# A change to a kernel

A Trainium2 kernel in Tile for eight cores. Each change is traced through the code before it is run; then its result is given, and at the end why.

## The inputs

From the reference program:

~~~python
kernel_name = 'mk_adj_preln_d2_adj_r2_103d2d'
_drawn_inputs = setup_float32
def setup_float32(seed: int=0):
    np.random.seed(seed)
    _w = jnp.asarray
    def _rec_inputs():
        import jax
        import jax.numpy as jnp
        _gk = jax.random.key(0)
        x = -0.000929 + 1 * jax.random.normal(jax.random.fold_in(_gk, 1), (4096, 128), jnp.float32)
        _w = (1.0 + jnp.arange(4096, dtype=jnp.float32)) ** (-0.5)
        _w = _w / _w.mean()
        _pij = jnp.clip(0.000976562 * _w[:, None] * _w[None, :], 0.0, 1.0)
        _a = jax.random.uniform(jax.random.fold_in(_gk, 2), (4096, 4096)) < _pij
        _a = jnp.logical_or(_a, jnp.eye(4096, dtype=bool))
        _af = _a.astype(jnp.float32)
        adj = _af
        return (x, adj)
    x, adj = _rec_inputs()
    def _L0_gnn_setup():
        import jax, jax.numpy as jnp
        import numpy as np
        N = 4096
        D = 128
        EDGE_P = 0.005
        key = jax.random.key(0)
        kx, ka, kb = jax.random.split(key, 3)
        x = jax.random.normal(kx, (N, D), dtype=jnp.float32)
        adj = (jax.random.uniform(ka, (N, N)) < EDGE_P).astype(jnp.float32)
        adj = jnp.maximum(adj, jnp.eye(N, dtype=jnp.float32))
        beta = jax.random.uniform(kb, (1,), dtype=jnp.float32)
        return {'x': x, 'adj': adj, 'beta': beta}
    _L0_gnn_all = _L0_gnn_setup()
    _L0_gnn_in = {k: v for k, v in _L0_gnn_all.items() if k in ('beta',)}
    del _L0_gnn_all
    def _L1_gnn_setup():
        import jax, jax.numpy as jnp
        import numpy as np
        key = jax.random.key(0)
        k1, k2, k3, k4 = jax.random.split(key, 4)
        n, in_dim, out_dim = (8192, 128, 128)
        h = jax.random.normal(k1, (n, in_dim), dtype=jnp.float32)
        adj = jax.random.uniform(k2, (n, n), dtype=jnp.float32)
        W_self = jax.random.normal(k3, (in_dim, out_dim), dtype=jnp.float32) * (1.0 / np.sqrt(in_dim))
        W_neigh = jax.random.normal(k4, (in_dim, out_dim), dtype=jnp.float32) * (1.0 / np.sqrt(in_dim))
        return {'h': h, 'adj': adj, 'W_self': W_self, 'W_neigh': W_neigh}
    _L1_gnn_all = _L1_gnn_setup()
    _L1_gnn_in = {k: v for k, v in _L1_gnn_all.items() if k in ('W_self', 'W_neigh')}
    del _L1_gnn_all
    return {'x': x, 'adj': adj, 'L0_gnn_beta': _L0_gnn_in['beta'], 'L1_gnn_W_self': _L1_gnn_in['W_self'], 'L1_gnn_W_neigh': _L1_gnn_in['W_neigh']}
def setup_float32(seed=0):
    import zlib
    import numpy as np
    out = dict(_drawn_inputs(seed))
    spreads = {}
    factors = {}
    for name, (base, spread) in spreads.items():
        noise = np.random.default_rng([zlib.crc32(name.encode()), seed]).standard_normal(out[name].shape)
        drawn = base * np.exp(spread * noise) if base else spread * noise
        out[name] = jnp.asarray(drawn.astype(out[name].dtype))
    for name, factor in factors.items():
        out[name] = (out[name] * factor).astype(out[name].dtype)
    return out
def setup_inputs():
    return {k: jnp.asarray(v).astype(jnp.bfloat16) for k, v in setup_float32(0).items()}
~~~

## The kernel

This version passes the check below.

~~~python
from concourse import mybir
import concourse.bass as bass
from concourse.masks import make_identity
A = mybir.ActivationFunctionType
O = mybir.AluOpType
BF = mybir.dt.bfloat16
F32 = mybir.dt.float32
def input_shard_spec():
    return {}
def kernel(tc, ins, outs):
    nc = tc.nc
    x, adj, beta = ins["x"], ins["adj"], ins["L0_gnn_beta"]
    wself, wneigh = ins["L1_gnn_W_self"], ins["L1_gnn_W_neigh"]
    out = outs[0]
    groups = [list(range(8))]
    pid = nc.sync.partition_id()
    xv = x.rearrange("(kq r b j two) d -> kq r j b (two d)", kq=4, r=8, b=2, j=32, two=2)
    av = adj.rearrange("(kp r b j two) (kq c) -> b two kq r j kp c", kp=4, r=8, b=2, j=32, two=2, kq=4)
    ov = out.rearrange("(kq r b j two) d -> b kq j r (two d)", kq=4, r=8, b=2, j=32, two=2)
    with tc.sbuf_pool(name="const", bufs=1) as cp, \
            tc.sbuf_pool(name="work", bufs=2) as wp, \
            tc.sbuf_pool(name="ee", bufs=3) as ep, \
            tc.psum_pool(name="psS", bufs=2) as psS, \
            tc.psum_pool(name="psA", bufs=2) as psA, \
            tc.psum_pool(name="psT", bufs=2) as psT:
        xo = cp.tile([128, 4, 128], BF, name="xo")
        for kq in range(4):
            nc.sync.dma_start(
                out=xo[kq * 32:(kq + 1) * 32].rearrange("p (b t) d -> p b (t d)", b=2),
                in_=xv[kq, bass.ds(pid, 1)].rearrange("r j b e -> (r j) b e"))
        ident = cp.tile([128, 128], BF, name="ident")
        make_identity(nc, ident[:])
        ws = cp.tile([128, 128], BF, name="ws")
        wn = cp.tile([128, 128], BF, name="wn")
        bt = cp.tile([128, 1], BF, name="bt")
        nc.scalar.dma_start(out=bt[:], in_=beta[:].partition_broadcast(128))
        nc.scalar.dma_start(out=ws[:], in_=wself[:, :])
        nc.scalar.dma_start(out=wn[:], in_=wneigh[:, :])
        btf = cp.tile([128, 1], F32, name="btf")
        nc.vector.tensor_copy(btf[:], bt[:])
        araw = [cp.tile([128, 4, 1024], BF, name=f"araw{s}") for s in range(4)]
        aT = [cp.tile([128, 16, 128, 2], BF, name=f"aT{s}") for s in range(4)]
        for s in range(4):
            for kq in range(4):
                nc.sync.dma_start(
                    out=araw[s][kq * 32:(kq + 1) * 32],
                    in_=av[s // 2, s % 2, kq, bass.ds(pid, 1)].rearrange("r j kp c -> (r j) kp c"))
        mine_h = cp.tile([128, 4, 130], BF, name="mine_h")
        mine_t = cp.tile([128, 512], BF, name="mine_t")
        hq = cp.tile([128, 512], BF, name="hq")
        every_h = cp.tile([128, 8, 4, 130], BF, name="every_h")
        every_t = cp.tile([128, 8, 512], BF, name="every_t")
        mine_g = [cp.tile([128, 130], BF, name=f"mine_g{s}") for s in range(4)]
        every_g = [cp.tile([128, 8, 130], BF, name=f"every_g{s}") for s in range(4)]
        mine_f = [cp.tile([128, 2, 128], BF, name=f"mine_f{b}") for b in range(2)]
        every_f = [cp.tile([128, 8, 256], BF, name=f"every_f{b}") for b in range(2)]
        nc.gpsimd.memset(mine_h[:, :, 128:130], 1.0)
        for s in range(4):
            nc.gpsimd.memset(mine_g[s][:, 128:130], 1.0)
        neghalf = cp.tile([128, 8], F32, name="neghalf")
        nc.gpsimd.memset(neghalf[:], -0.5)
        with tc.collective(replica_groups=groups, sems=8,
                           shared_outs=[every_h[:], every_t[:]] + [g[:] for g in every_g]
                           + [f[:] for f in every_f]) as cc:
            st = cp.tile([128, 4, 6], F32, name="st")
            mv = cp.tile([128, 4, 2], F32, name="mv")
            z0 = cp.tile([128, 4, 128], BF, name="z0")
            sq = cp.tile([128, 4, 128], BF, name="sq")
            vs = cp.tile([128, 8], F32, name="vs")
            s2 = cp.tile([128, 4], F32, name="s2")
            pw = cp.tile([128, 8], F32, name="pw")
            for s in range(4):
                nc.vector.bn_stats(st[:, s, :], xo[:, s, :])
                nc.vector.bn_aggr(mv[:, s, :], st[:, s, :])
                nc.vector.tensor_scalar(z0[:, s, :], xo[:, s, :], mv[:, s, 0:1], 0.0, op0=O.subtract, op1=O.max)
                nc.scalar.activation(sq[:, s, :], z0[:, s, :], A.Square, accum_out=s2[:, s:s + 1])
            nc.vector.tensor_scalar(vs[:, 0:4], mv[:, :, 1], 1e-5, None, op0=O.add)
            nc.vector.scalar_tensor_tensor(vs[:, 4:8], vs[:, 0:4], 1e-7, s2[:], op0=O.mult, op1=O.add)
            nc.gpsimd.tensor_tensor(pw[:], vs[:], neghalf[:], op=O.pow)
            hn = cp.tile([128, 4, 128], BF, name="hn")
            tp = psT.tile([128, 512], BF, name="tp", tag="misc")
            for s in range(4):
                nc.vector.tensor_scalar(hn[:, s, :], z0[:, s, :], pw[:, 4 + s:5 + s], None, op0=O.mult)
                nc.tensor.transpose(tp[:, s * 128:(s + 1) * 128], hn[:, s, :], ident[:])
            nc.vector.tensor_copy(mine_t[:], tp[:])
            nc.scalar.activation(hq[:], tp[:], A.Copy, scale=btf[:, 0:1])
            cc.remote_dma_broadcast_einops(every_t[:], mine_t[:], remote_sem=cc.sems[0], repeat="R p f -> S p R f")
            cc.wait_inc(cc.sems[0], 16, acquire=[every_t[:]])
            for s in range(4):
                nc.vector.tensor_scalar(mine_h[:, s, 0:128], z0[:, s, :], pw[:, s:s + 1], None, op0=O.mult)
            cc.remote_dma_broadcast_einops(every_h[:], mine_h[:], remote_sem=cc.sems[1], repeat="R p s f -> S p R s f")
            cc.wait_inc(cc.sems[1], 16, acquire=[every_h[:]])
            base = [cp.tile([128, 128], F32, name=f"base{s}") for s in range(4)]
            for s in range(4):
                nc.vector.transpose(
                    aT[s][:].rearrange("p m q t -> p m (q t)").bitcast(F32).rearrange("p m (kp j) -> p kp m j", j=32),
                    araw[s][:].bitcast(F32).rearrange("p kp (m c) -> p kp m c", c=32))
                acc = psA.tile([128, 129], F32, name="acc", tag="acc")
                for c in range(4):
                    sp = psS.tile([128, 4, 2, 128], F32, name="sp", tag="sp")
                    for mm in range(4):
                        m = c * 4 + mm
                        for par in range(2):
                            kt = m * 2 + par
                            r, sl = kt // 4, kt % 4
                            nc.tensor.matmul(sp[:, mm, par, :], every_t[:, r, sl * 128:(sl + 1) * 128],
                                             hq[:, s * 128:(s + 1) * 128], start=True, stop=True)
                    e = ep.tile([128, 4, 128, 2], BF, name="e", tag="e")
                    nc.scalar.activation(e[:].rearrange("p m q t -> p m t q"), sp[:], A.Exp)
                    pt = ep.tile([128, 4, 128, 2], BF, name="pt", tag="pt")
                    nc.vector.tensor_tensor(pt[:], e[:], aT[s][:, c * 4:(c + 1) * 4], op=O.mult)
                    for mm in range(4):
                        m = c * 4 + mm
                        for par in range(2):
                            kt = m * 2 + par
                            r, sl = kt // 4, kt % 4
                            nc.tensor.matmul(acc[:], pt[:, mm, :, par], every_h[:, r, sl, 0:129],
                                             start=(kt == 0), stop=(kt == 31))
                ri = wp.tile([128, 1], F32, name="ri", tag="ri")
                nc.vector.reciprocal(ri[:], acc[:, 128:129])
                x1 = wp.tile([128, 128], F32, name="x1", tag="x1")
                nc.vector.scalar_tensor_tensor(x1[:], acc[:, 0:128], ri[:, 0:1], xo[:, s, :], op0=O.mult, op1=O.add)
                st1 = wp.tile([128, 6], F32, name="st1", tag="st1")
                mv1 = wp.tile([128, 2], F32, name="mv1", tag="mv1")
                nc.vector.bn_stats(st1[:], x1[:])
                nc.vector.bn_aggr(mv1[:], st1[:])
                z1 = wp.tile([128, 128], BF, name="z1", tag="z1")
                nc.vector.tensor_scalar(z1[:], x1[:], mv1[:, 0:1], 0.0, op0=O.subtract, op1=O.max)
                v1 = wp.tile([128, 1], F32, name="v1", tag="v1")
                rs = wp.tile([128, 1], F32, name="rs", tag="rs")
                nc.vector.tensor_scalar(v1[:], mv1[:, 1:2], 1e-5, None, op0=O.add)
                nc.gpsimd.tensor_tensor(rs[:], v1[:], neghalf[:, 0:1], op=O.pow)
                tp1 = psT.tile([128, 128], BF, name="tp1", tag="misc")
                nc.tensor.transpose(tp1[:], z1[:], ident[:])
                z1t = wp.tile([128, 128], BF, name="z1t", tag="z1t")
                nc.vector.tensor_copy(z1t[:], tp1[:])
                gp = psT.tile([128, 256], F32, name="gp", tag="misc")
                nc.tensor.matmul(gp[:, 0:128], z1t[:], wn[:], start=True, stop=True)
                nc.tensor.matmul(gp[:, 128:256], z1t[:], ws[:], start=True, stop=True)
                nc.vector.tensor_scalar(mine_g[s][:, 0:128], gp[:, 0:128], rs[:, 0:1], None, op0=O.mult)
                cc.remote_dma_broadcast_einops(every_g[s][:], mine_g[s][:], remote_sem=cc.sems[2 + s],
                                               repeat="R p f -> S p R f")
                cc.wait_inc(cc.sems[2 + s], 16, acquire=[every_g[s][:]])
                nc.vector.scalar_tensor_tensor(base[s][:], gp[:, 128:256], rs[:, 0:1], x1[:], op0=O.mult, op1=O.add)
            a2 = [psS.tile([128, 2, 512], F32, name="a2", tag="sp") for _ in range(2)]
            for sl in range(4):
                for s in range(4):
                    for r in range(8):
                        kt = r * 4 + sl
                        nc.tensor.matmul(a2[s // 2][:, s % 2, 0:129], aT[s][:, kt // 2, :, kt % 2],
                                         every_g[sl][:, r, 0:129], start=(sl == 0 and r == 0),
                                         stop=(sl == 3 and r == 7))
            for s in range(4):
                rd = wp.tile([128, 1], F32, name="rd", tag="rd")
                ap = a2[s // 2][:, s % 2, :]
                nc.vector.tensor_scalar(rd[:], ap[:, 128:129], 1.0, None, op0=O.max)
                nc.vector.reciprocal(rd[:], rd[:])
                nc.vector.scalar_tensor_tensor(mine_f[s // 2][:, s % 2, :], ap[:, 0:128], rd[:, 0:1], base[s][:],
                                               op0=O.mult, op1=O.add)
            for b in range(2):
                cc.remote_dma_broadcast_einops(every_f[b][:], mine_f[b][:].rearrange("p t d -> p (t d)"),
                                               remote_sem=cc.sems[6 + b], repeat="R p f -> S p R f")
                cc.wait_inc(cc.sems[6 + b], 16, acquire=[every_f[b][:]])
            for b in range(2):
                for kq in range(4):
                    nc.sync.dma_start(out=ov[b, kq], in_=every_f[b][kq * 32:(kq + 1) * 32])
~~~

## The check

Each version is built for the chip and then run in the instruction-level simulator with its race detector on. The run must end, and the outputs must be finite and agree with the reference within bounds. A version can fail by a data race, a semaphore race, a deadlock, NaN or inf, wrong values, a read of memory that it has not written, or a refusal by the build. The simulator fills memory that was never written with NaN and refuses most reads of bytes that still belong to an earlier tile. Tile gives a tile its slot at its first write; tiles of one tag take their slots in the order in which the code first writes them, while other ready work may be reordered; a deadlock over slots is found when the kernel is built.

## Change 1, to the kernel above

~~~diff
--- before.py
+++ after.py
@@ -3,8 +3,10 @@
 from concourse.masks import make_identity
 A = mybir.ActivationFunctionType
 O = mybir.AluOpType
+E = mybir.EngineType
 BF = mybir.dt.bfloat16
 F32 = mybir.dt.float32
+POOL_CHUNKS = (1, 4, 6, 9, 11)
 def input_shard_spec():
     return {}
 def kernel(tc, ins, outs):
@@ -14,111 +16,152 @@
     out = outs[0]
     groups = [list(range(8))]
     pid = nc.sync.partition_id()
-    xv = x.rearrange("(kq r b j two) d -> kq r j b (two d)", kq=4, r=8, b=2, j=32, two=2)
-    av = adj.rearrange("(kp r b j two) (kq c) -> b two kq r j kp c", kp=4, r=8, b=2, j=32, two=2, kq=4)
-    ov = out.rearrange("(kq r b j two) d -> b kq j r (two d)", kq=4, r=8, b=2, j=32, two=2)
+    xv = x.rearrange("(p r s) d -> r p s d", r=8, s=4)
+    av = adj.rearrange("(kp j r s) (kq c) -> s r kq j kp c", kp=4, j=32, r=8, s=4, kq=4)
+    ov = out.rearrange("(p r b t) d -> b p r (t d)", r=8, b=2, t=2)
     with tc.sbuf_pool(name="const", bufs=1) as cp, \
             tc.sbuf_pool(name="work", bufs=2) as wp, \
-            tc.sbuf_pool(name="ee", bufs=3) as ep, \
+            tc.sbuf_pool(name="ee", bufs=6) as ep, \
             tc.psum_pool(name="psS", bufs=2) as psS, \
-            tc.psum_pool(name="psA", bufs=2) as psA, \
-            tc.psum_pool(name="psT", bufs=2) as psT:
-        xo = cp.tile([128, 4, 128], BF, name="xo")
-        for kq in range(4):
-            nc.sync.dma_start(
-                out=xo[kq * 32:(kq + 1) * 32].rearrange("p (b t) d -> p b (t d)", b=2),
-                in_=xv[kq, bass.ds(pid, 1)].rearrange("r j b e -> (r j) b e"))
-        ident = cp.tile([128, 128], BF, name="ident")
-        make_identity(nc, ident[:])
-        ws = cp.tile([128, 128], BF, name="ws")
-        wn = cp.tile([128, 128], BF, name="wn")
-        bt = cp.tile([128, 1], BF, name="bt")
-        nc.scalar.dma_start(out=bt[:], in_=beta[:].partition_broadcast(128))
-        nc.scalar.dma_start(out=ws[:], in_=wself[:, :])
-        nc.scalar.dma_start(out=wn[:], in_=wneigh[:, :])
-        btf = cp.tile([128, 1], F32, name="btf")
-        nc.vector.tensor_copy(btf[:], bt[:])
-        araw = [cp.tile([128, 4, 1024], BF, name=f"araw{s}") for s in range(4)]
-        aT = [cp.tile([128, 16, 128, 2], BF, name=f"aT{s}") for s in range(4)]
-        for s in range(4):
-            for kq in range(4):
-                nc.sync.dma_start(
+            tc.psum_pool(name="psA", bufs=1) as psA, \
+            tc.psum_pool(name="psT", bufs=1) as psT, \
+            tc.psum_pool(name="psL", bufs=1) as psL:
+        def ct(shape, dt, name):
+            return cp.tile(shape, dt, name=name)
+        xo = ct([128, 4, 128], BF, "xo")
+        ident = ct([128, 128], BF, "ident")
+        ws, wn = ct([128, 128], BF, "ws"), ct([128, 128], BF, "wn")
+        bt, btf = ct([128, 1], BF, "bt"), ct([128, 1], F32, "btf")
+        araw = [ct([128, 4, 1024], BF, f"araw{s}") for s in range(4)]
+        aT = [ct([128, 2, 8, 128, 2], BF, f"aT{s}") for s in range(4)]
+        mine_h = ct([128, 4, 130], BF, "mine_h")
+        mine_t = [ct([128, 2, 128], BF, f"mine_t{b}") for b in range(2)]
+        hq = ct([128, 4, 128], BF, "hq")
+        every_h = ct([128, 8, 4, 130], BF, "every_h")
+        every_t = [ct([128, 8, 2, 128], BF, f"every_t{b}") for b in range(2)]
+        mine_g = [ct([128, 130], BF, f"mine_g{s}") for s in range(4)]
+        every_g = [ct([128, 8, 130], BF, f"every_g{s}") for s in range(4)]
+        mine_f = [ct([128, 2, 128], BF, f"mine_f{b}") for b in range(2)]
+        every_f = [ct([128, 8, 256], BF, f"every_f{b}") for b in range(2)]
+        st = ct([128, 4, 6], F32, "st")
+        mv = ct([128, 4, 2], F32, "mv")
+        z0 = ct([128, 4, 128], BF, "z0")
+        sq = ct([128, 4, 128], BF, "sq")
+        s2 = ct([128, 4], F32, "s2")
+        rn = ct([128, 4], F32, "rn")
+        rh = ct([128, 4], F32, "rh")
+        hn = ct([128, 4, 128], BF, "hn")
+        junk = ct([128, 512], BF, "junk")
+        tiny, neghalf = ct([128, 2], F32, "tiny"), ct([128, 1], F32, "neghalf")
+        je = ct([128, 1], F32, "je")
+        with tc.collective(replica_groups=groups, sems=9,
+                           shared_outs=[every_h[:]] + [t[:] for t in every_t] + [g[:] for g in every_g]
+                           + [f[:] for f in every_f]) as cc, \
+                tc.manual_schedule(engines={E.PE, E.Activation, E.DVE, E.Pool, E.SP}):
+            def bcast(dst, src, k, pat):
+                cc.remote_dma_broadcast_einops(dst[:], src[:], remote_sem=cc.sems[k], repeat=pat)
+                cc.wait_inc(cc.sems[k], 16, acquire=[dst[:]])
+            def load_adj(s):
+                return [nc.sync.dma_start(
                     out=araw[s][kq * 32:(kq + 1) * 32],
-                    in_=av[s // 2, s % 2, kq, bass.ds(pid, 1)].rearrange("r j kp c -> (r j) kp c"))
-        mine_h = cp.tile([128, 4, 130], BF, name="mine_h")
-        mine_t = cp.tile([128, 512], BF, name="mine_t")
-        hq = cp.tile([128, 512], BF, name="hq")
-        every_h = cp.tile([128, 8, 4, 130], BF, name="every_h")
-        every_t = cp.tile([128, 8, 512], BF, name="every_t")
-        mine_g = [cp.tile([128, 130], BF, name=f"mine_g{s}") for s in range(4)]
-        every_g = [cp.tile([128, 8, 130], BF, name=f"every_g{s}") for s in range(4)]
-        mine_f = [cp.tile([128, 2, 128], BF, name=f"mine_f{b}") for b in range(2)]
-        every_f = [cp.tile([128, 8, 256], BF, name=f"every_f{b}") for b in range(2)]
-        nc.gpsimd.memset(mine_h[:, :, 128:130], 1.0)
-        for s in range(4):
-            nc.gpsimd.memset(mine_g[s][:, 128:130], 1.0)
-        neghalf = cp.tile([128, 8], F32, name="neghalf")
-        nc.gpsimd.memset(neghalf[:], -0.5)
-        with tc.collective(replica_groups=groups, sems=8,
-                           shared_outs=[every_h[:], every_t[:]] + [g[:] for g in every_g]
-                           + [f[:] for f in every_f]) as cc:
-            st = cp.tile([128, 4, 6], F32, name="st")
-            mv = cp.tile([128, 4, 2], F32, name="mv")
-            z0 = cp.tile([128, 4, 128], BF, name="z0")
-            sq = cp.tile([128, 4, 128], BF, name="sq")
-            vs = cp.tile([128, 8], F32, name="vs")
-            s2 = cp.tile([128, 4], F32, name="s2")
-            pw = cp.tile([128, 8], F32, name="pw")
-            for s in range(4):
+                    in_=av[s, bass.ds(pid, 1), kq].rearrange("r j kp c -> (r j) kp c")) for kq in range(4)]
+            nc.scalar.dma_start(out=bt[:], in_=beta[:].partition_broadcast(128))
+            nc.sync.dma_start(out=xo[:], in_=xv[bass.ds(pid, 1)].rearrange("r p s d -> (r p) s d"))
+            load_adj(0)
+            make_identity(nc, ident[:])
+            nc.vector.memset(junk[:], 0.0)
+            nc.vector.memset(je[:], 0.0)
+            nc.scalar.activation(je[:], je[:], A.Sqrt)
+            nc.gpsimd.memset(tiny[:, 0:1], 1e-12)
+            nc.gpsimd.memset(tiny[:, 1:2], 1e-5)
+            nc.gpsimd.memset(neghalf[:], -0.5)
+            nc.gpsimd.memset(mine_h[:, :, 128:130], 1.0)
+            for s in range(4):
+                nc.gpsimd.memset(mine_g[s][:, 128:130], 1.0)
+            nc.vector.tensor_copy(btf[:], bt[:])
+            warm = psS.tile([128, 2, 512], F32, name="warm", tag="sp")
+            for i in range(8):
+                nc.tensor.matmul(warm[:, i % 2, :], junk[:, 0:128], junk[:], start=True, stop=True)
+            def stats(s):
                 nc.vector.bn_stats(st[:, s, :], xo[:, s, :])
                 nc.vector.bn_aggr(mv[:, s, :], st[:, s, :])
                 nc.vector.tensor_scalar(z0[:, s, :], xo[:, s, :], mv[:, s, 0:1], 0.0, op0=O.subtract, op1=O.max)
                 nc.scalar.activation(sq[:, s, :], z0[:, s, :], A.Square, accum_out=s2[:, s:s + 1])
-            nc.vector.tensor_scalar(vs[:, 0:4], mv[:, :, 1], 1e-5, None, op0=O.add)
-            nc.vector.scalar_tensor_tensor(vs[:, 4:8], vs[:, 0:4], 1e-7, s2[:], op0=O.mult, op1=O.add)
-            nc.gpsimd.tensor_tensor(pw[:], vs[:], neghalf[:], op=O.pow)
-            hn = cp.tile([128, 4, 128], BF, name="hn")
-            tp = psT.tile([128, 512], BF, name="tp", tag="misc")
-            for s in range(4):
-                nc.vector.tensor_scalar(hn[:, s, :], z0[:, s, :], pw[:, 4 + s:5 + s], None, op0=O.mult)
-                nc.tensor.transpose(tp[:, s * 128:(s + 1) * 128], hn[:, s, :], ident[:])
-            nc.vector.tensor_copy(mine_t[:], tp[:])
-            nc.scalar.activation(hq[:], tp[:], A.Copy, scale=btf[:, 0:1])
-            cc.remote_dma_broadcast_einops(every_t[:], mine_t[:], remote_sem=cc.sems[0], repeat="R p f -> S p R f")
-            cc.wait_inc(cc.sems[0], 16, acquire=[every_t[:]])
-            for s in range(4):
-                nc.vector.tensor_scalar(mine_h[:, s, 0:128], z0[:, s, :], pw[:, s:s + 1], None, op0=O.mult)
-            cc.remote_dma_broadcast_einops(every_h[:], mine_h[:], remote_sem=cc.sems[1], repeat="R p s f -> S p R s f")
-            cc.wait_inc(cc.sems[1], 16, acquire=[every_h[:]])
-            base = [cp.tile([128, 128], F32, name=f"base{s}") for s in range(4)]
-            for s in range(4):
+            def normed(b):
+                sl = slice(2 * b, 2 * b + 2)
+                nc.vector.scalar_tensor_tensor(rn[:, sl], mv[:, sl, 1], 1e-7, s2[:, sl], op0=O.mult, op1=O.add)
+                nc.scalar.activation(rn[:, sl], rn[:, sl], A.Sqrt, bias=tiny[:, 0:1])
+                nc.vector.reciprocal(rn[:, sl], rn[:, sl])
+                tp = psT.tile([128, 2, 128], BF, name="tp", tag="misc")
+                for t in range(2):
+                    s = 2 * b + t
+                    nc.vector.tensor_scalar(hn[:, s, :], z0[:, s, :], rn[:, s:s + 1], None, op0=O.mult)
+                    nc.tensor.transpose(tp[:, t], hn[:, s, :], ident[:])
+                nc.vector.tensor_copy(mine_t[b][:], tp[:])
+                last = nc.scalar.activation(hq[:, sl], tp[:], A.Copy, scale=btf[:, 0:1])
+                bcast(every_t[b], mine_t[b], b, "R p t f -> S p R t f")
+                return last
+            stats(0)
+            stats(1)
+            stats(2)
+            normed(0)
+            stats(3)
+            normed(1)
+            nc.scalar.activation(rh[:], mv[:, :, 1], A.Sqrt, bias=tiny[:, 1:2])
+            nc.vector.reciprocal(rh[:], rh[:])
+            nc.scalar.activation(je[:], je[:], A.Exp)
+            for s in range(4):
+                h_last = nc.vector.tensor_scalar(mine_h[:, s, 0:128], z0[:, s, :], rh[:, s:s + 1], None, op0=O.mult)
+            bcast(every_h, mine_h, 2, "R p s f -> S p R s f")
+            first = True
+            for s in range(1, 4):
+                for ins_ in load_adj(s):
+                    if first:
+                        tc.add_manual_dep(ins_.ins, h_last.ins.name, mybir.DependencyInfo(mybir.DependencyClass.Sync, mybir.DependencyReason.DATA), reason="order of loads")
+                        first = False
+                if s == 1:
+                    nc.sync.dma_start(out=wn[:], in_=wneigh[:, :])
+                    nc.sync.dma_start(out=ws[:], in_=wself[:, :])
+            def T(s, kp):
                 nc.vector.transpose(
-                    aT[s][:].rearrange("p m q t -> p m (q t)").bitcast(F32).rearrange("p m (kp j) -> p kp m j", j=32),
-                    araw[s][:].bitcast(F32).rearrange("p kp (m c) -> p kp m c", c=32))
-                acc = psA.tile([128, 129], F32, name="acc", tag="acc")
-                for c in range(4):
-                    sp = psS.tile([128, 4, 2, 128], F32, name="sp", tag="sp")
-                    for mm in range(4):
-                        m = c * 4 + mm
-                        for par in range(2):
-                            kt = m * 2 + par
-                            r, sl = kt // 4, kt % 4
-                            nc.tensor.matmul(sp[:, mm, par, :], every_t[:, r, sl * 128:(sl + 1) * 128],
-                                             hq[:, s * 128:(s + 1) * 128], start=True, stop=True)
-                    e = ep.tile([128, 4, 128, 2], BF, name="e", tag="e")
-                    nc.scalar.activation(e[:].rearrange("p m q t -> p m t q"), sp[:], A.Exp)
-                    pt = ep.tile([128, 4, 128, 2], BF, name="pt", tag="pt")
-                    nc.vector.tensor_tensor(pt[:], e[:], aT[s][:, c * 4:(c + 1) * 4], op=O.mult)
-                    for mm in range(4):
-                        m = c * 4 + mm
-                        for par in range(2):
-                            kt = m * 2 + par
-                            r, sl = kt // 4, kt % 4
-                            nc.tensor.matmul(acc[:], pt[:, mm, :, par], every_h[:, r, sl, 0:129],
-                                             start=(kt == 0), stop=(kt == 31))
+                    aT[s][:].rearrange("p b r q t -> p (b r) (q t)").bitcast(F32)[:, :, kp * 32:(kp + 1) * 32],
+                    araw[s][:, kp, :].bitcast(F32).rearrange("p (j r b) -> p b r j", r=8, b=2))
+            sps, es, pts, accs = {}, {}, {}, {}
+            def S(i):
+                s, c = divmod(i, 4)
+                b, r0 = c // 2, (c % 2) * 4
+                sps[i] = sp = psS.tile([128, 4, 2, 128], F32, name="sp", tag="sp")
+                for rr in range(4):
+                    for par in range(2):
+                        nc.tensor.matmul(sp[:, rr, par, :], every_t[b][:, r0 + rr, par, :], hq[:, s, :],
+                                         start=True, stop=True)
+            def X(i):
+                es[i] = e = ep.tile([128, 4, 128, 2], BF, name="e", tag="e")
+                nc.scalar.activation(e[:].rearrange("p m q t -> p m t q"), sps[i][:], A.Exp)
+            def M(i):
+                s, c = divmod(i, 4)
+                b, r0 = c // 2, (c % 2) * 4
+                pts[i] = pt = ep.tile([128, 4, 128, 2], BF, name="pt", tag="pt")
+                eng = nc.gpsimd if i in POOL_CHUNKS else nc.vector
+                eng.tensor_tensor(pt[:], es[i][:], aT[s][:, b, r0:r0 + 4], op=O.mult)
+            done = {}
+            def PV(i):
+                s, c = divmod(i, 4)
+                b, r0 = c // 2, (c % 2) * 4
+                if s not in accs:
+                    accs[s] = psA.tile([128, 129], F32, name="acc", tag="acc")
+                    done[s] = 0
+                for rr in range(4):
+                    for par in range(2):
+                        nc.tensor.matmul(accs[s][:], pts[i][:, rr, :, par], every_h[:, r0 + rr, 2 * b + par, 0:129],
+                                         start=(done[s] == 0), stop=(done[s] == 31))
+                        done[s] += 1
+            x1s, rss, z1ts = {}, {}, {}
+            def LN1(s):
+                acc = accs[s]
                 ri = wp.tile([128, 1], F32, name="ri", tag="ri")
                 nc.vector.reciprocal(ri[:], acc[:, 128:129])
-                x1 = wp.tile([128, 128], F32, name="x1", tag="x1")
+                x1s[s] = x1 = ct([128, 128], F32, f"x1_{s}")
                 nc.vector.scalar_tensor_tensor(x1[:], acc[:, 0:128], ri[:, 0:1], xo[:, s, :], op0=O.mult, op1=O.add)
                 st1 = wp.tile([128, 6], F32, name="st1", tag="st1")
                 mv1 = wp.tile([128, 2], F32, name="mv1", tag="mv1")
@@ -126,41 +169,64 @@
                 nc.vector.bn_aggr(mv1[:], st1[:])
                 z1 = wp.tile([128, 128], BF, name="z1", tag="z1")
                 nc.vector.tensor_scalar(z1[:], x1[:], mv1[:, 0:1], 0.0, op0=O.subtract, op1=O.max)
-                v1 = wp.tile([128, 1], F32, name="v1", tag="v1")
-                rs = wp.tile([128, 1], F32, name="rs", tag="rs")
-                nc.vector.tensor_scalar(v1[:], mv1[:, 1:2], 1e-5, None, op0=O.add)
-                nc.gpsimd.tensor_tensor(rs[:], v1[:], neghalf[:, 0:1], op=O.pow)
+                rss[s] = rs = ct([128, 1], F32, f"rs{s}")
+                nc.gpsimd.tensor_scalar(rs[:], mv1[:, 1:2], 1e-5, None, op0=O.add)
+                nc.gpsimd.tensor_tensor(rs[:], rs[:], neghalf[:], op=O.pow)
                 tp1 = psT.tile([128, 128], BF, name="tp1", tag="misc")
                 nc.tensor.transpose(tp1[:], z1[:], ident[:])
-                z1t = wp.tile([128, 128], BF, name="z1t", tag="z1t")
+                z1ts[s] = z1t = ct([128, 128], BF, f"z1t{s}")
                 nc.vector.tensor_copy(z1t[:], tp1[:])
-                gp = psT.tile([128, 256], F32, name="gp", tag="misc")
-                nc.tensor.matmul(gp[:, 0:128], z1t[:], wn[:], start=True, stop=True)
-                nc.tensor.matmul(gp[:, 128:256], z1t[:], ws[:], start=True, stop=True)
-                nc.vector.tensor_scalar(mine_g[s][:, 0:128], gp[:, 0:128], rs[:, 0:1], None, op0=O.mult)
-                cc.remote_dma_broadcast_einops(every_g[s][:], mine_g[s][:], remote_sem=cc.sems[2 + s],
-                                               repeat="R p f -> S p R f")
-                cc.wait_inc(cc.sems[2 + s], 16, acquire=[every_g[s][:]])
-                nc.vector.scalar_tensor_tensor(base[s][:], gp[:, 128:256], rs[:, 0:1], x1[:], op0=O.mult, op1=O.add)
-            a2 = [psS.tile([128, 2, 512], F32, name="a2", tag="sp") for _ in range(2)]
-            for sl in range(4):
+                gp = psT.tile([128, 128], F32, name="gp", tag="misc")
+                nc.tensor.matmul(gp[:], z1t[:], wn[:], start=True, stop=True)
+                nc.vector.tensor_scalar(mine_g[s][:, 0:128], gp[:], rs[:, 0:1], None, op0=O.mult)
+                bcast(every_g[s], mine_g[s], 3 + s, "R p f -> S p R f")
+            for kp in range(4):
+                T(0, kp)
+            pend = []
+            S(0)
+            for i in range(16):
+                X(i)
+                if i < 15:
+                    S(i + 1)
+                for j in list(pend):
+                    if i >= j + (4 if j in POOL_CHUNKS else 2) and j // 4 == min(p // 4 for p in pend):
+                        PV(j)
+                        pend.remove(j)
+                        if done[j // 4] == 32:
+                            LN1(j // 4)
+                M(i)
+                if i < 12:
+                    T(i // 4 + 1, i % 4)
+                pend.append(i)
+            for j in pend:
+                PV(j)
+            LN1(3)
+            base = [ct([128, 128], F32, f"base{s}") for s in range(4)]
+            a2 = [psL.tile([128, 129], F32, name=f"a2_{s}") for s in range(2)]
+            a2.append(psS.tile([128, 129], F32, name="a2_2", tag="sp"))
+            a2.append(psS.tile([128, 129], F32, name="a2_3", tag="sp"))
+            def L1(s, sl):
+                for r in range(8):
+                    nc.tensor.matmul(a2[s][:], aT[s][:, sl // 2, r, :, sl % 2], every_g[sl][:, r, 0:129],
+                                     start=(sl == 0 and r == 0), stop=(sl == 3 and r == 7))
+            for s in range(4):
+                gs = psT.tile([128, 128], F32, name="gs", tag="misc")
+                nc.tensor.matmul(gs[:], z1ts[s][:], ws[:], start=True, stop=True)
+                nc.vector.scalar_tensor_tensor(base[s][:], gs[:], rss[s][:, 0:1], x1s[s][:], op0=O.mult, op1=O.add)
+            for sl in range(3):
                 for s in range(4):
-                    for r in range(8):
-                        kt = r * 4 + sl
-                        nc.tensor.matmul(a2[s // 2][:, s % 2, 0:129], aT[s][:, kt // 2, :, kt % 2],
-                                         every_g[sl][:, r, 0:129], start=(sl == 0 and r == 0),
-                                         stop=(sl == 3 and r == 7))
-            for s in range(4):
+                    L1(s, sl)
+            for s in range(4):
+                L1(s, 3)
                 rd = wp.tile([128, 1], F32, name="rd", tag="rd")
-                ap = a2[s // 2][:, s % 2, :]
-                nc.vector.tensor_scalar(rd[:], ap[:, 128:129], 1.0, None, op0=O.max)
+                nc.vector.tensor_scalar(rd[:], a2[s][:, 128:129], 1.0, None, op0=O.max)
                 nc.vector.reciprocal(rd[:], rd[:])
-                nc.vector.scalar_tensor_tensor(mine_f[s // 2][:, s % 2, :], ap[:, 0:128], rd[:, 0:1], base[s][:],
+                nc.vector.scalar_tensor_tensor(mine_f[s // 2][:, s % 2, :], a2[s][:, 0:128], rd[:, 0:1], base[s][:],
                                                op0=O.mult, op1=O.add)
+                if s % 2:
+                    b = s // 2
+                    cc.remote_dma_broadcast_einops(every_f[b][:], mine_f[b][:].rearrange("p t d -> p (t d)"),
+                                                   remote_sem=cc.sems[7 + b], repeat="R p f -> S p R f")
+                    cc.wait_inc(cc.sems[7 + b], 16, acquire=[every_f[b][:]])
             for b in range(2):
-                cc.remote_dma_broadcast_einops(every_f[b][:], mine_f[b][:].rearrange("p t d -> p (t d)"),
-                                               remote_sem=cc.sems[6 + b], repeat="R p f -> S p R f")
-                cc.wait_inc(cc.sems[6 + b], 16, acquire=[every_f[b][:]])
-            for b in range(2):
-                for kq in range(4):
-                    nc.sync.dma_start(out=ov[b, kq], in_=every_f[b][kq * 32:(kq + 1) * 32])
+                nc.sync.dma_start(out=ov[b], in_=every_f[b][:])
~~~

### Trace

1. The diff, hunk by hunk.
- Header: `E` and `POOL_CHUNKS` are added.
- Views: `xv`, `av` and `ov` number nodes as p*32 + r*4 + s.
- Pools: `ee` goes to 6 buffers, `psA` and `psT` to 1; `psL` is new.
- Tiles: `ct` helper, `every_t` split in two, `junk`, `tiny`, `je`, `rn`, `rh` added.
- Collective: 9 semaphores, and `tc.manual_schedule` over five engines.
- Prologue: warm matmuls, Sqrt plus reciprocal instead of pow, one manual dependency on the loads.
- Main loop: `T`, `S`, `X`, `M`, `PV`, `LN1` are software-pipelined, with five products on Pool.
- Tail: `gs` matmuls, `a2` in four tiles, two output DMAs.

2. Node layout. Row of `adj` = kp*1024 + j*32 + r*4 + s, and 4*32*8*4 = 4096. `araw[s]` holds partition kq*32+j, free (kp, c), with column kq*1024 + c. Read as F32 pairs, c = 2*(j'*16 + r'*2 + b) + t, so the column is (kq*32+j')*32 + r'*4 + 2b + t. The 32x32 transpose puts j' on the partition: p = kq*32+j', and q = kp*32+j. Thus `aT[s][p, b, r, q, t]` is the edge from query q to key node (p, r, 2b+t). `PV` uses `every_h[:, r0 + rr, 2 * b + par, 0:129]` and `L1` uses `aT[s][:, sl // 2, r, :, sl % 2]`; both agree. `ov` returns (p, r, b, t), with `mine_f[s // 2][:, s % 2, :]`. The numbering holds end to end.

3. Are the transpose operands compatible? The output is [128, 16, 32] F32 with steps 128 and 1. The input is [128, 2, 8, 32] with steps 1, 2 and 16. Both have 512 elements per partition, traversed (b, r) then 32. The input's b and r cannot merge, since b is outer with the smaller step. The ranks differ, where earlier both were 4-D. Counts and order agree and the last dim is 32 on both, so the values are right. Whether the builder demands equal rank is not visible in the printed lines; this remains a risk.

4. PSUM. `psS` is 2 slots of 4*2*128*4 = 4096 bytes, so 4 banks. `psA` 1, `psT` 1, and `psL` with names `a2_0` and `a2_1` 2. The total is 8 of 8. Each `sp` matmul writes 512 bytes inside one bank, each warm matmul exactly 2 KiB. SBUF growth is 12 KiB in `ee` and small tiles, far below the limit.

5. Normalisation. Before: (1e-7*(var+1e-5)+s2)^-0.5. Now sqrt(1e-7*var + s2 + 1e-12), then reciprocal; 1e-7*1e-5 = 1e-12, the same. `tiny` is set by Pool memsets before the Sqrt reads. `rh` uses `tiny[:, 1:2]` = 1e-5. `normed(0)` reads columns 0 and 1 of `s2` and `mv`, both written by `stats(0)` and `stats(1)`. `je` is memset before its Sqrt, and then exp(0) is finite.

6. Order in the loop, by hand, with delay 4 for chunks 1, 4, 6, 9, 11 and 2 otherwise. i=2: PV0. i=4: PV2. i=5: PV1, PV3, `done[0]` = 32, `LN1(0)`. i=7: PV5. i=8: PV4. i=9: PV7. i=10: PV6, `LN1(1)`, PV8. i=12: PV10. i=13: PV9. i=15: PV11, `LN1(2)`, PV12, PV13. Afterwards PV14, PV15, then `LN1(3)`. Could acc 1 be opened before acc 0 closes? The min over `pend` prevents it, and `LN1(s)` is emitted before the next group's first PV. Each group runs 32 matmuls with start at 0 and stop at 31, so out-of-order chunks still add correctly.

7. Can slots deadlock with every engine in program order? `sp` i+1 needs X(i-1), emitted earlier. `warm` takes one slot and has no reader; its release needs only its matmuls. pt 6 needs PV0 (i=2), pt 7 needs PV2 (i=4), pt 10 needs PV5 (i=7), pt 12 needs PV7 (i=9), pt 15 needs PV10 (i=12). All were emitted before the M that needs them. `e` i+6 needs only a slot freed by an earlier M. `psT`: tp1 is read by the z1t copy before `gp`; `gp` is read by the mine_g scale before the next tp1; `gs` likewise, reader first. `a2_2` and `a2_3` take the slots of chunks 14 and 15, whose exps are earlier. Every wait points backwards in the text, so no cycle forms.

8. Does T precede M? T(i//4+1, i%4) gives aT[1] in i=0..3, aT[2] in 4..7, aT[3] in 8..11; the first uses are M(4), M(8), M(12). aT[0] is complete before the loop. Pool reads of aT in M(4) are cross-engine and carry tracked dependencies.

9. Pool legality. The Trainium skill on GPSIMD bars PSUM. `M` reads `es` and `aT` in SBUF, and `rs` comes from `mv1` in SBUF. The in-place `pow` after the add is Pool to Pool on the same partitions, so each core reads its own share, and Tile tracks the dependency too. `acc` and `gp` are touched by PE and VectorE only.

10. Semaphores. 0 and 1 serve `every_t`, 2 `every_h`, 3 to 6 `every_g`, 7 and 8 `every_f`: nine, each used once and waited for 16. Could a Pool wait in `bcast` hold back a peer? Each core sends before it waits and all run one order, so each send comes out. Every shared buffer is written by one broadcast and sits in `shared_outs`; `every_f` is sent after both halves of `mine_f` exist.

11. The manual dependency: `add_manual_dep(ins_.ins, h_last.ins.name, ...)`. If the load waits on `h_last`, the target is earlier on VectorE and no cycle appears. If the edge meant the reverse, the load is on SP and needs nothing `h_last` produces, except where an SP wait for a broadcast comes first; the printed lines do not show that. Data dependencies of `araw` remain tracked in either case. `wn` and `ws` load before `LN1(0)` reads `wn`.

12. PSUM bf16 transposes. `tp[:, t]` covers 128 unit-step bf16 elements starting at byte 0 or 256. The skill's PSUM page gives correct placement for aligned pairs of even runs. VectorE and ScalarE both read `tp`'s bank, and Tile serialises same-bank pairs.

13. Weighing. No fault is certain. The residual risks are the builder's view of the unequal transpose ranks and the manual edge. The riskiest new access is acc reuse through a single `psA` buffer with reordered chunks; it is closed by `j // 4 == min(p // 4 for p in pend)`. The forecast is a pass.

Verdict before the run: it passes the check (chance of passing: 77 in 100).

### Result

The version passed the check.

## Why change 1 passed

A near version deadlocked:

~~~text
concourse.bass_interp.DeadlockException: Deadlock detected!
Tile acc_603 (needed by I-604, InstMatmult from kernel.py::149) is waiting for a slot of tag 'acc' (without tag= or offset=, a tile's tag is its name) of pool 'psA' (bufs=1); all of that tag's slots are held by acc_524.
If the tiles on a line above must be live at the same time, raise bufs= for their tag or give some of them another tag.
Core 0, ins I-605, InstMatmult from kernel.py::149 deadlocked waiting for instruction I-604, InstMatmult from kernel.py::149 to start in instruction I-605
[cut]
~~~

From that version to this one (the hunks that bear on the fault; 6 others are left out):

~~~diff
--- before.py
+++ after.py
@@ -182,5 +190,5 @@
                     S(i + 1)
                 for j in list(pend):
-                    if i >= j + (4 if j in POOL_CHUNKS else 2):
+                    if i >= j + (4 if j in POOL_CHUNKS else 2) and j // 4 == min(p // 4 for p in pend):
                         PV(j)
                         pend.remove(j)
~~~

The place most easily broken is the single `psA` slot: `tc.psum_pool(name="psA", bufs=1)` serves the accumulators of all four groups, while the `PV` order is shuffled by delays of 4 (chunks in `POOL_CHUNKS`) or 2. Group 3 may open only after group 2 has had its four chunks and `LN1(2)` has read its tile.

Without the added test, chunk 12 is due at i=14 but chunk 11 (on Pool) only at i=15. `PV(12)` would then first write group 3's `acc` while group 2 still lacks `PV(11)`. The slot is released only after `LN1(2)`, which needs `PV(11)`, and that stands behind `PV(12)` on the tensor engine, kept in program order under `tc.manual_schedule`. This is a cycle. The near message fits: `acc_603` waits for the slot held by `acc_524`, and I-604 is a matmul; the tiles are likely those of groups 3 and 2, which the message does not name.

`j // 4 == min(p // 4 for p in pend)` holds chunk 12 back: at i=15 the order is `PV(11)`, `LN1(2)`, `PV(12)`, `PV(13)`. The deciding rule is the slot rule of the check and the message. Groups 0 to 2 do not cross even without the line.

On a chip. No chip run of this version is shown, and a pass in the simulator leaves that open.

The trace in hindsight. Step 6 decided it: the run by hand ends at i=15 with "PV11, `LN1(2)`, PV12, PV13", and the `min` over `pend` is named as the guard. It did not work out that chunk 12 would otherwise run at i=14, ahead of chunk 11. Step 10 is false in supposing "a Pool wait in `bcast`": `cc.wait_inc` by default executes nothing and holds no engine; later accesses to the `acquire` buffers wait. The pass settles, for this check, step 3's doubt about unequal transpose ranks and step 11's about the manual edge: the build accepted both, and no cycle formed.

To carry over. When accumulation chunks are reordered by per-chunk delays and the accumulator pool has one slot, list the issue order at every group boundary and confirm that no chunk of the next group precedes the last chunk and the reader of the current one.
